# A change to a kernel

A Trainium2 kernel in raw Bass. Each change is traced through the code before it is run; then its result is given, and at the end why.

## The inputs

The reference program's inputs, by name, type and shape:

~~~text
x: float32 [32, 100, 128]
ctx_1024: float32 [32, 1444, 128]
mask_BxS2_bf1: bool [32, 1444]
g_xattn: float32 [2]
g_ffn: float32 [2]
L0_xattn_Wq1: float32 [128, 128]
L0_xattn_Wk1: float32 [128, 128]
L0_xattn_Wv1: float32 [128, 128]
L0_xattn_Wq2: float32 [128, 128]
L0_xattn_Wk2: float32 [128, 128]
L0_xattn_Wv2: float32 [128, 128]
L0_xattn_fc1_w: float32 [128, 128]
L0_xattn_fc1_b: float32 [128]
L0_xattn_fc2_w: float32 [128, 128]
L0_xattn_fc2_b: float32 [128]
L0_xattn_ln1_g: float32 [128]
L0_xattn_ln1_b: float32 [128]
L0_xattn_ln2_g: float32 [128]
L0_xattn_ln2_b: float32 [128]
L0_xattn_ln3_g: float32 [128]
L0_xattn_ln3_b: float32 [128]
L0_ffn_w_gate: float32 [512, 128]
L0_ffn_w_up: float32 [512, 128]
L0_ffn_w_down: float32 [128, 512]
L1_xattn_Wq: float32 [128, 128]
L1_xattn_bq: float32 [128]
L1_xattn_Wk: float32 [128, 128]
L1_xattn_bk: float32 [128]
L1_xattn_Wv: float32 [128, 128]
L1_xattn_bv: float32 [128]
L1_xattn_Wo: float32 [128, 128]
L1_xattn_bo: float32 [128]
L1_ffn_Wq: float32 [128, 128]
L1_ffn_bq: float32 [128]
L1_ffn_Wk: float32 [128, 128]
L1_ffn_bk: float32 [128]
L1_ffn_Wv: float32 [128, 128]
L1_ffn_bv: float32 [128]
L1_ffn_Wo: float32 [128, 128]
L1_ffn_bo: float32 [128]
L1_ffn_gW: float32 [128, 8]
L1_ffn_gb: float32 [8]
L1_ffn_W1: float32 [8, 128, 256]
L1_ffn_b1: float32 [8, 256]
L1_ffn_W2: float32 [8, 256, 128]
L1_ffn_b2: float32 [8, 128]
L1_ffn_ln1_g: float32 [128]
L1_ffn_ln1_b: float32 [128]
L1_ffn_ln2_g: float32 [128]
L1_ffn_ln2_b: float32 [128]
~~~

## The kernel

This version passes the check below. Parts that the changes do not touch are left out, as marked.

~~~python
from contextlib import ExitStack
import concourse.bass as bass
from concourse import mybir
F32 = mybir.dt.float32
F32R = mybir.dt.float32r
BF16 = mybir.dt.bfloat16
U8 = mybir.dt.uint8
U32 = mybir.dt.uint32
ALU = mybir.AluOpType
ACT = mybir.ActivationFunctionType
AX = mybir.AxisListType
D = 128
T = 100
S = 1444
BATCH = 32
GROUP = 4
GROUPS = BATCH // GROUP
TG = GROUP * T
# ... lines 19 to 21 left out
KT = -(-S // D)
REST = S - (KT - 1) * D
CHUNK = 482
SPAD = 3 * CHUNK
# ... lines 26 to 29 left out
INNER = 512
# ... lines 31 to 34 left out
ROUND = 12582912.0
# ... lines 36 to 40 left out
TILES_ROW = 6
LEFT = 32
# ... lines 43 to 47 left out
A_NORMS, A_TURNS, UNITS = 6, 5, BATCH // GROUP
C_NORMS, C_TURNS = 3, 3
# ... lines 50 to 56 left out
CCOL = {n: i for i, n in enumerate(CNAMES)}
# ... lines 58 to 70 left out
Q_PARTS = ((0, 136), (136, 132), (268, 132))
# ... lines 72 to 83 left out
moe_g_ready moe_h_ready moe_y_psum os_ready out_ready out_scaled r_used sub_ready u_ready w_ready w_stored
wo_psum x_ready xb_ready xin_ready yT_psum yT_ready y_back_psum y_ready y_scaled
""".split()
A_SIGNALS = """
# ... lines 88 to 94 stand in the diff
        def sb(name, shape, dt=F32):
            return ctx.enter_context(nc.sbuf_tensor(name, shape, dt))
        def dram(name, shape):
            return nc.dram_tensor(name, shape, F32, kind="Internal").ap()
        def places(name, count):
            return [ctx.enter_context(nc.semaphore(f"{name}{p}")) for p in range(count)]
        t = Shared()
        t.sem = {n: ctx.enter_context(nc.semaphore(n)) for n in SIGNALS}
        t.ct_loaded, t.ks_loaded = places("ct_loaded", 2), places("ks_loaded", 2)
        t.att_stored = places("att_stored", GROUP)
        t.qrow_loaded, t.mask_loaded = places("qrow_loaded", 2), places("mask_loaded", 2)
        t.psum = ctx.enter_context(nc.psum_tensor("psum", [D, 8, 512], F32))
        pen_dram = dram("pen_scratch", [BATCH, S])
        x1 = dram("x1_scratch", [T, BATCH, D])
# ... lines 109 to 119 left out
        t.tanhs = sb("tanhs", [T, 4])
        t.ones = sb("ones", [D, D])
        t.cut_row = sb("cut_row", [1, D], BF16)
        t.xbq = sb("xbq", [D, 8])
        t.carrier = sb("carrier", [1, 1])
        t.ident = t.K[:, K_ID:K_ID + D]
        t.mask16 = t.K[:, K_M16:K_M16 + HEADS]
        def w(name):
            return t.W[:, WCOL[name]:WCOL[name] + D]
        def col(name):
            return t.C[:, CCOL[name]:CCOL[name] + 1]
        def row(name):
            return t.R[:, RROW[name]:RROW[name] + D].unsqueeze(1).to_broadcast([T, GROUP, D])
        def bank(b, rows=D, cols=512, at=0):
            return t.psum[0:rows, b, at:at + cols]
        def tok_bank(b):
            return t.psum[0:T, b, :].rearrange("p (j d) -> p j d", j=GROUP)
        def ts_(j, n=T):
            return slice(j * n, (j + 1) * n)
        def linker(dve, chain):
            state = {"n": 0, "base": 0}
            def link(ins, plain=False):
                state["n"] += 1
                ins.then_inc(chain, 1)
                dve.wait_ge(chain, state["base"] + state["n"])
                if plain:
                    nc.vector.memset(t.carrier[:, :], 0.0)
            return link, state
        t.w, t.col, t.row, t.bank, t.tok_bank, t.ts_, t.linker = w, col, row, bank, tok_bank, ts_, linker
# ... lines 149 to 152 left out
def setup(nc, t, mask, wpack, cpack, rpack, kpack, b2, wgu, pen_dram):
    with ExitStack() as ctx:
        sem, wscale = t.sem, t.wscale
# ... lines 156 to 185 left out
        def _(pe):
            mm = nc.tensor.matmul
# ... lines 188 to 194 left out
        def _(dve):
            v = nc.vector
            link, state = t.linker(dve, sem["setup_chain"])
            ts = v.tensor_scalar
# ... lines 199 to 214 left out
def stage_a(nc, t, x, ctxn, ctxt, x1, h3t):
    with ExitStack() as ctx:
        def sb(name, shape, dt=F32):
            return ctx.enter_context(nc.sbuf_tensor("a_" + name, shape, dt))
        psum, K, wscale, tanhs, ident = t.psum, t.K, t.wscale, t.tanhs, t.ident
        w, col, row, bank, tok_bank = t.w, t.col, t.row, t.bank, t.tok_bank
# ... lines 221 to 223 left out
        sem = {n: nc.alloc_semaphore(name=n) for n in A_SIGNALS}
        ct_loaded, cn_loaded, x_loaded = places("a_ct_loaded", 3), places("a_cn_loaded", 3), places("a_x_loaded", UNITS)
        var, rstd_ready, shifted, normed = (places(n, A_NORMS) for n in ("a_var", "a_rstd", "a_shifted", "a_normed"))
        turned, tokT = places("a_turned", A_TURNS), places("a_tokT", A_TURNS)
        x1_stored, h3t_stored = places("x1_stored", 4), places("h3t_stored", 2)
        XIN = sb("XIN", [T, UNITS, GROUP, D])
        Y = sb("Y", [T, UNITS, GROUP, D])
        RT = sb("RT", [D, UNITS, TG])
        CT = sb("CT", [D, 3, SPAD])
        CN = sb("CN", [D, 3, KT, D])
        P = sb("P", [D, 2 * SPAD + 2 * KT * T])
        H = sb("H", [T, 3, GROUP, D])
# ... lines 236 to 242 stand in the diff
        HQT = sb("HQT", [D, 2, TG], BF16)
        AQ = sb("AQ", [T, 2, INNER])
        AQT = sb("AQT", [D, 2, TG], BF16)
# ... lines 246 to 252 left out
        sm = sb("sm", [T, 2, 12, GROUP])
        rsum = sb("rsum", [T, BATCH])
        peak = sb("peak", [T, 2, 2])
# ... lines 256 to 262 stand in the diff
        consts = sb("consts", [T, 3])
        bias2 = sb("bias2", [T, D])
        PJ = P[0:T, 0:2 * SPAD].rearrange("p (m k) -> p m k", m=2)
        PTA = P[:, 2 * SPAD:].rearrange("p (m k t) -> p m k t", m=2, k=KT)
        RT1 = P[:, 0:2 * TG].rearrange("p (m c) -> p m c", m=2)
        VS = P[0:T, 2 * TG:2 * TG + 2 * INNER].rearrange("p (m j d) -> p m j d", m=2, j=GROUP)
# ... lines 269 to 278 stand in the diff
                for step, lag in steps:
                    if 0 <= tick - lag < UNITS:
                        step(tick - lag)
        @block.sync
        def _(sp):
            def load_ctx(m):
                sp.dma_start(CT[:, m % 3, 0:S], ctxt[m]).then_inc(ct_loaded[m % 3], 16)
                sp.dma_start(CN[:, m % 3, 0:KT - 1, :],
                             ctxn[m][0:(KT - 1) * D, :].rearrange("(k p) d -> p k d", p=D)).then_inc(cn_loaded[m % 3], 16)
                sp.dma_start(CN[0:REST, m % 3, KT - 1, :], ctxn[m][(KT - 1) * D:S, :]).then_inc(cn_loaded[m % 3], 16)
            for u in range(UNITS):
                sp.dma_start(XIN[:, u, :, :], x[:, u * GROUP:(u + 1) * GROUP, :]).then_inc(x_loaded[u], 16)
            sp.wait_ge(sem["a_cleared"], 1)
            for m in range(BATCH):
                if m >= 3:
                    sp.wait_ge(sem["z2T_psum"], m - 2)
                load_ctx(m)
# ... lines 296 to 302 stand in the diff
            for place in range(4):
                sp.wait_ge(x1_stored[place], 16 * UNITS // 4)
            for place in range(2):
                sp.wait_ge(h3t_stored[place], 16 * UNITS // 2)
        @block.gpsimd
        def _(pool):
# ... lines 309 to 312 left out
            pl.tensor_tensor(bias2[:, :], t.R[:, RROW["ln2b"]:RROW["ln2b"] + D], t.R[:, RROW["fc2b"]:RROW["fc2b"] + D], ALU.add)
# ... lines 314 to 316 left out
            def rstd(k):
                def step(u):
                    pool.wait_ge(var[k], u + 1)
                    pl.tensor_tensor(rs[:, k, u % 2, :], ve[:, k, u % 2, :], half[:, :], ALU.pow).then_inc(rstd_ready[k], 1)
                    pool.wait_ge(rstd_ready[k], u + 1)
                    pl.tensor_tensor(nb[:, k, u % 2, :], vm[:, k, u % 2, :], rs[:, k, u % 2, :], ALU.mult).then_inc(shifted[k], 1)
                return step
            def gain1(u):
                pool.wait_ge(normed[1], u + 1)
                pl.tensor_tensor(Y[:, u, :, :], Y[:, u, :, :], row("ln1g"), ALU.mult).then_inc(sem["scaled1"], 1)
                pool.wait_ge(sem["scaled1"], u + 1)
                pl.tensor_tensor(Y[:, u, :, :], Y[:, u, :, :], row("ln1b"), ALU.add).then_inc(sem["y1_ready"], 1)
# ... lines 329 to 347 stand in the diff
                def step(u):
                    p = u % 2
                    act.wait_ge(shifted[k], u + 1)
                    for j in range(GROUP):
                        last = nc.scalar.activation(dst(u)[:, j, :], src(u)[:, j, :], ACT.Identity,
                                                    scale=rs[:, k, p, j:j + 1], bias=nb[:, k, p, j:j + 1])
                    last.then_inc(normed[k], 1)
                return step
            def turned0(u):
                act.wait_ge(turned[0], u + 1)
                nc.scalar.copy(HT[:, u % 2, :], bank(0, D, TG)).then_inc(tokT[0], 1)
# ... lines 359 to 361 left out
            def exponent1(u):
                p = u % 2
                act.wait_ge(sem["sm1_ready"], u + 1)
                for j in range(GROUP):
                    last = nc.scalar.activation(E1[:, p, j, :], E1[:, p, j, :], ACT.Exp, scale=DK_SCALE,
                                                bias=sm[:, p, 1, j:j + 1], accum_out=sm[:, p, 2, j:j + 1])
# ... lines 368 to 370 left out
                nc.scalar.copy(RT[:, u, :], bank(7, D, TG)).then_inc(sem["rT2_ready"], 1)
# ... lines 372 to 374 left out
                act.wait_ge(sem["v1_psum"], u + 1)
                nc.scalar.copy(VS[:, u % 2, :, :], tok_bank(2)).then_inc(sem["v1_ready"], 1)
            def weights1(u):
                act.wait_ge(sem["e1T_psum"], u + 1)
                nc.scalar.copy(E1T[:, u % 2, :], bank(5, T, TG)).then_inc(sem["e1T_ready"], 1)
# ... lines 380 to 382 left out
            def cut_row(m):
                act.wait_ge(sem["len2_ready"], m + 1)
                if m:
                    act.wait_ge(sem["s2m_psum"], m)
                nc.scalar.activation(prow[:, :], key_pos[:, :], ACT.Relu, bias=zsum[:, m % 2:m % 2 + 1]).then_inc(sem["row_ready"], 1)
            def probabilities(m):
# ... lines 389 to 396 stand in the diff
                if r == 0 and m >= 2:
                    act.wait_ge(sem["z2T_psum"], m - 1)
                if r < 2:
                    nc.scalar.copy(PTA[:, m % 2, 4 * r:4 * r + 4, :],
                                   bank(6 + r, D, TG).rearrange("p (k t) -> p k t", k=4)).then_inc(sem["pT_ready"], 1)
# ... lines 402 to 425 stand in the diff
            def turned4(u):
                act.wait_ge(turned[4], u + 1)
                if u >= 2:
                    act.wait_ge(h3t_stored[u % 2], 16 * (u // 2))
                nc.scalar.copy(HOUT[:, u % 2, :], bank(0, D, TG)).then_inc(sem["hout_ready"], 1)
            def gate(j):
                def step(u):
                    m = u * GROUP + j
                    act.wait_ge(sem["gu_psum"], m + 1)
                    act.wait_ge(sem["factors_ready"], u + 1)
                    nc.scalar.activation(EG[:, m % 8, :], bank(4 + 2 * (m % 2), T, INNER), ACT.Silu,
                                         scale=sm[:, u % 2, 6, j:j + 1]).then_inc(sem["eg_ready"], 1)
                return step
            def quantised(j):
                def step(u):
                    m = u * GROUP + j
                    act.wait_ge(sem["inner_ready"], u + 1)
                    nc.scalar.activation(AQ[:, m % 2, :], EG[:, m % 8, :], ACT.Identity, scale=sm[:, u % 2, 10, j:j + 1],
                                         bias=consts[:, 2:3]).then_inc(sem["aq_ready"], 1)
                return step
            def inner_turned(j):
                def step(u):
                    m = u * GROUP + j
                    act.wait_ge(sem["aqT_psum"], m + 1)
                    if m >= 2:
# ... lines 451 to 463 stand in the diff
            def turn(b, src, signal):
                for j in range(GROUP):
                    last = nc.tensor.transpose(bank(b, D, T, j * T), src[:, j, :], ident[0:T, 0:T])
                last.then_inc(signal, 1)
            def lengths(u):
                pe.wait_ge(sem["len1_ready"], u + 1)
                mm(bank(3 + u % 2, T, GROUP, TG), t.ones[0:1, 0:T], len1[:, u % 2, :], start=True, stop=True).then_inc(sem["len1_psum"], 1)
# ... lines 471 to 474 left out
                pe.wait_ge(sem["y1_ready"], u + 1)
                if u:
                    pe.wait_ge(sem["rT2_ready"], u)
# ... lines 478 to 481 left out
                    pe.wait_ge(sem["v1_ready"], u)
# ... lines 483 to 485 left out
                last.then_inc(sem["v1_psum"], 1)
# ... lines 487 to 499 left out
                    pe.wait_ge(sem["sm1_ready"], u - 1)
# ... lines 501 to 503 left out
            def weigh1(u):
                pe.wait_ge(sem["e1T_ready"], u + 1)
                pe.wait_ge(sem["v1_ready"], u + 1)
                if u:
                    pe.wait_ge(var[1], u)
                for j in range(GROUP):
                    last = mm(bank(6, T, D, j * D), E1T[:, u % 2, t.ts_(j)], VS[:, u % 2, j, :], start=True, stop=True)
# ... lines 511 to 597 stand in the diff
                    mm(bank(b, T), HQT[:, u % 2, t.ts_(j)], t.wq_int[:, 0:INNER], start=True, stop=True)
                    mm(bank(b + 1, T), HQT[:, u % 2, t.ts_(j)], t.wq_int[:, INNER:2 * INNER], start=True, stop=True)\
                        .then_inc(sem["gu_psum"], 1)
                return step
            def down(j):
                def step(u):
# ... lines 604 to 607 left out
                    for c in range(4):
                        x_ = nc.tensor.transpose(bank(3, D, T, c * T), AQ[:, m % 2, c * D:(c + 1) * D], ident[0:T, 0:T])
                    x_.then_inc(sem["aqT_psum"], 1)
                    if j == 0 and u:
                        pe.wait_ge(var[5], u)
                    pe.wait_ge(sem["aqT_ready"], m + 1)
                    for c in range(4):
                        x_ = mm(bank(2, T, D, j * D), AQT[:, m % 2, t.ts_(c)],
# ... lines 616 to 625 stand in the diff
            v = nc.vector
            link, state = t.linker(dve, sem["a_chain"])
            ts = v.tensor_scalar
            dve.wait_ge(sem["a_cleared"], 1)
            ts(consts[:, 0:1], wscale[0:T, 3:4], 0.5, None, ALU.mult)
            ts(consts[:, 1:2], wscale[0:T, 5:6], tanhs[:, 2:3], None, ALU.mult)
            link(v.memset(consts[:, 2:3], ROUND))
            def moments(k, u, src):
# ... lines 634 to 650 left out
            def mask_scores(u):
# ... lines 652 to 662 left out
                ts(s[:, 1, :], s[:, 0, :], -DK_SCALE, None, ALU.mult).then_inc(sem["sm1_ready"], 1)
            def residual1(u):
                p = u % 2
                dve.wait_ge(sem["z1_psum"], u + 1)
                link(v.reciprocal(sm[:, p, 2, :], sm[:, p, 2, :]))
                for j in range(GROUP):
                    last = v.scalar_tensor_tensor(out=U[:, p, j, :], in0=tok_bank(6)[:, j, :], scalar=sm[:, p, 2, j:j + 1],
                                                  in1=H[:, u % 3, j, :], op0=ALU.mult, op1=ALU.add)
# ... lines 671 to 719 stand in the diff
            def inner(j):
                def step(u):
                    m = u * GROUP + j
                    s = sm[:, u % 2, :, :]
# ... lines 724 to 729 left out
                    link(v.tensor_reduce(s[:, 8, j:j + 1], E, AX.X, ALU.max, apply_absolute_value=True))
                return step
            def scale_inner(u):
                s = sm[:, u % 2, :, :]
                link(ts(s[:, 9, :], s[:, 8, :], 1e-5, 1.0 / 127.0, ALU.max, ALU.mult))
# ... lines 735 to 750 stand in the diff
QUERY_SLOTS = (((0, 0), (1, 0), (2, 0), (3, 5)), ((4, 0), (5, 5)), ((6, 0),), ())
def main_maxima():
    used, mains = [0, 0], []
# ... lines 754 to 769 left out
    after = not last or j + 2 < GROUP
# ... lines 771 to 794 left out
def stage_b(nc, t, ctxt, mask, pen_dram, h3t, att):
    with ExitStack() as ctx:
        def sb(name, shape, dt=F32):
            return ctx.enter_context(nc.sbuf_tensor("b_" + name, shape, dt))
        sem, psum, K, W, xbq = t.sem, t.psum, t.K, t.W, t.xbq
        w, col, bank, ts_ = t.w, t.col, t.bank, t.ts_
        HT = sb("HT", [D, TG])
# ... lines 802 to 805 left out
        CT = sb("CT", [D, 2, SPAD])
# ... lines 807 to 849 left out
        def _(sp):
# ... lines 851 to 864 left out
            def stack_maxima(g, j):
                sp.wait_ge(sem["nm_ready"], g * GROUP + (j + 1))
                for r, part in enumerate((NMH, NML)):
                    rows = slice(MAX_ROW + 4 * r, MAX_ROW + 4 * r + ROW + 1, ROW)
# ... lines 869 to 910 left out
        def _(pool):
# ... lines 912 to 941 left out
            def divide(g, j):
# ... lines 943 to 952 left out
                bias = t.C[:, CCOL["xv0"]:CCOL["xv0"] + 2].unsqueeze(2).to_broadcast([D, 2, 2 * T])
# ... lines 954 to 1227 left out
        def sb(name, shape, dt=F32):
            return ctx.enter_context(nc.sbuf_tensor("c_" + name, shape, dt))
        def places(name, count):
            return [ctx.enter_context(nc.semaphore(f"{name}{p}")) for p in range(count)]
        psum, K, tanhs, ident = t.psum, t.K, t.tanhs, t.ident
        w, col, row, bank, tok_bank = t.w, t.col, t.row, t.bank, t.tok_bank
        sem = {n: ctx.enter_context(nc.semaphore(n)) for n in C_SIGNALS}
        var, rstd_ready, shifted, normed = (places(n, C_NORMS) for n in ("c_var", "c_rstd", "c_shifted", "c_normed"))
        turned, tokT = places("c_turned", C_TURNS), places("c_tokT", C_TURNS)
        loaded, stored, g_loaded = places("c_loaded", 2), places("c_stored", 2), places("c_g_loaded", 2)
        XIN = sb("XIN", [T, 2, GROUP, D])
        AIN = sb("AIN", [D, 2, TG])
        X = sb("X", [T, UNITS, GROUP, D])
        Y = sb("Y", [T, UNITS, GROUP, D])
        YT = sb("YT", [D, UNITS, TG])
        H = sb("H", [T, 3, GROUP, D])
        HT = sb("HT", [D, TG])
# ... lines 1245 to 1252 left out
        U = sb("U", [T, 2, GROUP, D])
        U2 = sb("U2", [T, 2, GROUP, D])
        U3 = sb("U3", [T, 2, GROUP, D])
# ... lines 1256 to 1262 left out
        rows = sb("rows", [T, 3, D])
        peak = sb("peak", [T, 2, 8])
# ... lines 1265 to 1267 left out
        sm = sb("sm", [T, 2, 2, GROUP])
# ... lines 1269 to 1275 left out
        SLOTS = 2 * GROUP
# ... lines 1277 to 1327 left out
            def rstd(k, u):
                pool.wait_ge(var[k], u + 1)
                pl.tensor_tensor(rs[:, k, u % 2, :], ve[:, k, u % 2, :], half[:, :], ALU.pow).then_inc(rstd_ready[k], 1)
# ... lines 1331 to 1385 left out
            def normalise(k, u, src, dst):
                p = u % 2
                act.wait_ge(shifted[k], u + 1)
                for j in range(GROUP):
                    last = nc.scalar.activation(dst[:, j, :], src[:, j, :], ACT.Identity, scale=rs[:, k, p, j:j + 1],
                                                bias=nb[:, k, p, j:j + 1])
                last.then_inc(normed[k], 1)
# ... lines 1393 to 1421 left out
            def keep(k):
                act.wait_ge(sem["fpT_psum"], k + 1)
                if k >= 2:
                    act.wait_ge(sem["fo_psum"], k - 1)
                nc.scalar.copy(PT[:, k % 2, :, :], psum[0:T, 4:6, 0:TG]).then_inc(sem["fpT_ready"], 1)
# ... lines 1427 to 1436 left out
            def turned2(u):
                act.wait_ge(turned[2], u + 1)
                nc.scalar.copy(YT[:, u, :], bank(7, D, TG)).then_inc(tokT[2], 1)
# ... lines 1440 to 1447 left out
            def rectify(n):
                u, e = divmod(n, EXPERTS)
                for f in range(2):
                    act.wait_ge(sem["moe_h_psum"], 2 * n + f + 1)
                    if f == 0 and n >= 2:
                        act.wait_ge(sem["moe_y_psum"], n - 1)
                    c = CB1 + 2 * e + f
                    nc.scalar.activation(HE[:, n % 2, f, :], bank((2 * n + f) % 4, D, TG), ACT.Relu,
                                         bias=t.C[:, c:c + 1]).then_inc(sem["moe_h_ready"], 1)
# ... lines 1457 to 1516 left out
            def turn(src, signal):
                for j in range(GROUP):
                    last = nc.tensor.transpose(bank(7, D, T, j * T), src[:, j, :], ident[0:T, 0:T])
                last.then_inc(signal, 1)
# ... lines 1521 to 1616 left out
            def outer(u):
                pe.wait_ge(tokT[1], u + 1)
                pe.wait_ge(sem["fu_ready"], min((u + 1) * GROUP + 1, BATCH))
                project(7, OT, w("fo"), sem["wo_psum"])
            def turn2(u):
                pe.wait_ge(sem["y_ready"], u + 1)
                if u + 2 < UNITS:
                    pe.wait_ge(sem["fv_ready"], u + 3)
                elif u < LAST:
                    pe.wait_ge(sem["r_used"], u + 1)
                else:
                    pe.wait_ge(sem["r_used"], UNITS)
                turn(Y[:, u], turned[2])
            def gate(u):
                pe.wait_ge(tokT[2], u + 1)
                pe.wait_ge(sem["fu_ready"], min((u + 2) * GROUP, BATCH))
                project(7, YT[:, u], t.W[:, WGATE:WGATE + EXPERTS], sem["gate_psum"], EXPERTS)
# ... lines 1634 to 1730 left out
            def moments(k, u, src):
                p = u % 2
                for j in range(GROUP):
                    last = v.bn_stats(stats_[:, k, p, j, :], src[:, j, :])
                link(last, plain=True)
                for j in range(GROUP):
                    last = v.bn_aggr(mv[:, k, p, j, :], stats_[:, k, p, j, :])
                link(last)
                ts(ve[:, k, p, :], mv[:, k, p, :, 1], EPS, None, ALU.add).then_inc(var[k], 1)
# ... lines 1740 to 1904 left out
        stack, bias = np.zeros((D, D), f), np.zeros(D, f)
# ... lines 1906 to 1914 left out
    cols = {"fc1": a["L0_xattn_fc1_b"], "xq": a["L1_xattn_bq"][row_dims], "xk": a["L1_xattn_bk"][row_dims], "xv0": bv[0].reshape(D), "xv1": bv[1].reshape(D),
            "fq": a["L1_ffn_bq"], "fk": a["L1_ffn_bk"], "fv": a["L1_ffn_bv"]}
    cpack = np.stack([cols[n] for n in CNAMES] + list(a["L1_ffn_b1"].reshape(FT, D)) + bq, axis=1)
    rows = {"ln1g": a["L0_xattn_ln1_g"], "ln1b": a["L0_xattn_ln1_b"], "ln2g": a["L0_xattn_ln2_g"], "ln2b": a["L0_xattn_ln2_b"],
            "ln3g": a["L0_xattn_ln3_g"], "ln3b": a["L0_xattn_ln3_b"], "fc2b": a["L0_xattn_fc2_b"], "xbo": a["L1_xattn_bo"],
            "fbo": a["L1_ffn_bo"], "fln1g": a["L1_ffn_ln1_g"], "fln1b": a["L1_ffn_ln1_b"],
            "fln2g": a["L1_ffn_ln2_g"], "fln2b": a["L1_ffn_ln2_b"]}
# ... lines 1922 to 1929 left out
    row = p % ROW
# ... lines 1931 to 1958 left out
~~~

## The check

Each version is built for the chip and then run in the instruction-level simulator with its race detector on. The run must end, and the outputs must be finite and agree with the reference within bounds. A version can fail by a data race, a semaphore race, a deadlock, NaN or inf, wrong values, a read of memory that it has not written, or a refusal by the build. The simulator fills memory that was never written with NaN and refuses most reads of bytes that still belong to an earlier tile.

## Change 1, to the kernel above

~~~diff
--- before.py
+++ after.py
@@ -88,7 +88,7 @@
 a_chain a_cleared a_out_ready aqT_psum aqT_ready aq_ready down_psum e1T_psum e1T_ready e1_ready e2_ready eg_ready
 f1_psum f1_ready f2_psum factors_ready gu_psum gu_used hout_ready inner_ready len1_psum len1_ready len2_ready
 max2_ready pT_psum pT_ready quant_ready r2_psum rT2_ready rT_ready r_psum row_ready s1_psum s2_psum s2m_psum scaled1
-scaled2 scaled3 sm1_ready v1_psum v1_ready y1_ready y2_ready y3_ready yb_ready z1_psum z2T_psum z2T_ready z2_psum
+scaled2 scaled3 sm1_ready v1_psum v1_ready y1_ready y2_ready y3_ready z1_psum z2T_psum z2T_ready z2_psum
 """.split()
 def build(nc, x, ctxn, ctxt, mask, wpack, cpack, rpack, kpack, w1, w2, b2, wgu, out):
     with ExitStack() as ctx:
@@ -236,7 +236,7 @@
         U = sb("U", [T, 2, GROUP, D])
         HT = sb("HT", [D, 2, TG])
         HT2 = sb("HT2", [D, 2, TG])
-        Y2 = sb("Y2", [T, 2, GROUP, D])
+        Y3 = sb("Y3", [T, 2, GROUP, D])
         YB = sb("YB", [T, 2, GROUP, D])
         UQ = sb("UQ", [T, 2, GROUP, D])
         U5 = sb("U5", [T, 2, GROUP, D])
@@ -256,7 +256,7 @@
         len1 = sb("len1", [1, 2, GROUP])
         zeros = sb("zeros", [1, 2, 4])
         zsum = sb("zsum", [1, 2])
-        nz = sb("nz", [1, 3, CHUNK], BF16)
+        nz = sb("nz", [1, 3, 512], BF16)
         prow = sb("prow", [1, SPAD], BF16)
         key_pos = sb("key_pos", [1, SPAD])
         half = sb("half", [T, GROUP])
@@ -269,10 +269,19 @@
         E1 = P[0:T, 1824:1824 + 2 * TG].rearrange("p (m j k) -> p m j k", m=2, j=GROUP)
         E1T = P[0:T, 2624:2624 + 2 * TG].rearrange("p (m c) -> p m c", m=2)
         EG = CN[0:T, :, :, :].rearrange("p a b c -> p (a b c)")[:, 0:8 * INNER].rearrange("p (m c) -> p m c", m=8)
-        flat = CT[0:T, :, :].rearrange("p a b -> p (a b)")
-        X = flat[:, 0:4 * INNER].rearrange("p (m j d) -> p m j d", m=4, j=GROUP)
-        U3 = flat[:, 4 * INNER:6 * INNER].rearrange("p (m j d) -> p m j d", m=2, j=GROUP)
-        Y3 = flat[:, 6 * INNER:8 * INNER].rearrange("p (m j d) -> p m j d", m=2, j=GROUP)
+        SLOTS = BATCH + 2 * (UNITS + 3)
+        def due(s, lag):
+            u, rest = divmod(s - lag, GROUP)
+            return u - 1 if rest == 0 and 1 <= u <= UNITS else None
+        def hop(s, rows, cols):
+            return bank(5 if s < BATCH else 1, rows, cols)
+        def hop_tokens(s):
+            return tok_bank(5 if s < BATCH else 1)
+        def chunks(m):
+            parts = [(c, 2 * (m % 2) + c, min(512, SPAD - 512 * c)) for c in range(3)]
+            return parts if m % 2 == 0 else parts[1:] + parts[:1]
+        def all_scores(m):
+            return psum[0:T, 2 * (m % 2):2 * (m % 2) + 3, :].rearrange("p b c -> p (b c)")[:, 0:SPAD]
         block = ctx.enter_context(nc.Block())
         def ticks(steps, count):
             for tick in range(count):
@@ -296,7 +305,7 @@
             for u in range(UNITS + 1):
                 if u < UNITS:
                     sp.wait_ge(sem["a_out_ready"], u + 1)
-                    sp.dma_start(x1[:, u * GROUP:(u + 1) * GROUP, :], X[:, u % 4, :, :]).then_inc(x1_stored[u % 4], 16)
+                    sp.dma_start(x1[:, u * GROUP:(u + 1) * GROUP, :], XIN[:, u, :, :]).then_inc(x1_stored[u % 4], 16)
                 if u:
                     sp.wait_ge(sem["hout_ready"], u)
                     sp.dma_start(h3t[:, (u - 1) * TG:u * TG], HOUT[:, (u - 1) % 2, :]).then_inc(h3t_stored[(u - 1) % 2], 16)
@@ -329,19 +338,30 @@
             def gain2(u):
                 p = u % 2
                 pool.wait_ge(normed[2], u + 1)
-                pl.tensor_tensor(Y2[:, p, :, :], Y2[:, p, :, :], row("ln2g"), ALU.mult).then_inc(sem["scaled2"], 1)
+                if u >= 2:
+                    pool.wait_ge(var[3], u - 1)
+                pl.tensor_tensor(Y[:, u, :, :], Y[:, u, :, :], row("ln2g"), ALU.mult).then_inc(sem["scaled2"], 1)
                 pool.wait_ge(sem["scaled2"], u + 1)
-                pl.tensor_tensor(U[:, p, :, :], Y2[:, p, :, :], row("ln2b"), ALU.add).then_inc(sem["y2_ready"], 1)
-                pl.tensor_tensor(YB[:, p, :, :], Y2[:, p, :, :], bias2[:, :].unsqueeze(1).to_broadcast([T, GROUP, D]), ALU.add)\
-                    .then_inc(sem["yb_ready"], 1)
+                pl.tensor_tensor(YB[:, p, :, :], Y[:, u, :, :], bias2[:, :].unsqueeze(1).to_broadcast([T, GROUP, D]), ALU.add)
+                pl.tensor_tensor(Y[:, u, :, :], Y[:, u, :, :], row("ln2b"), ALU.add).then_inc(sem["y2_ready"], 1)
             def gain3(u):
                 p = u % 2
                 pool.wait_ge(normed[3], u + 1)
                 pl.tensor_tensor(Y3[:, p, :, :], Y3[:, p, :, :], row("ln3g"), ALU.mult).then_inc(sem["scaled3"], 1)
                 pool.wait_ge(sem["scaled3"], u + 1)
                 pl.tensor_tensor(Y3[:, p, :, :], Y3[:, p, :, :], row("ln3b"), ALU.add).then_inc(sem["y3_ready"], 1)
+            def front(s):
+                for lag, step in ((1, rstd(2)), (6, rstd(3)), (2, gain2), (7, gain3), (8, rstd(4))):
+                    if due(s, lag) is not None:
+                        step(due(s, lag))
             ticks(((rstd(0), 0), (gain1, 3), (rstd(1), 2)), UNITS + 3)
-            ticks(((gain3, 1), (rstd(2), 0), (rstd(4), 1), (gain2, 0), (rstd(5), 3), (rstd(3), 0)), UNITS + 3)
+            for m in range(BATCH):
+                front(m)
+            for tick in range(UNITS + 3):
+                front(BATCH + 2 * tick)
+                if 2 <= tick < UNITS + 2:
+                    rstd(5)(tick - 2)
+                front(BATCH + 2 * tick + 1)
         @block.scalar
         def _(act):
             def normalise(k, src, dst):
@@ -389,8 +409,7 @@
                 act.wait_ge(sem["max2_ready"], m + 1)
                 if m >= 2:
                     act.wait_ge(sem["pT_psum"], (m - 1) * 3)
-                nc.scalar.activation(PJ[:, m % 2, :].rearrange("p (c k) -> p c k", c=3),
-                                     psum[0:T, 3 * (m % 2):3 * (m % 2) + 3, 0:CHUNK], ACT.Exp,
+                nc.scalar.activation(PJ[:, m % 2, :], all_scores(m), ACT.Exp,
                                      scale=DK_SCALE, bias=peak[:, m % 2, 1:2], accum_out=rsum[:, m:m + 1]).then_inc(sem["e2_ready"], 1)
             def keep(m, r):
                 act.wait_ge(sem["pT_psum"], m * 3 + r + 1)
@@ -402,24 +421,40 @@
                 else:
                     nc.scalar.copy(PTA[:, m % 2, 8:11, :], bank(6, D, 3 * T).rearrange("p (k t) -> p k t", k=3))
                     nc.scalar.copy(PTA[0:REST, m % 2, 11, :], bank(6, REST, T, 3 * T)).then_inc(sem["pT_ready"], 1)
+            def result(m):
+                act.wait_ge(sem["z2T_psum"], m + 1)
+                nc.scalar.copy(RT[:, m // GROUP, t.ts_(m % GROUP)], bank(7, D, T, TG)).then_inc(sem["z2T_ready"], 1)
+            def turned2(s, u):
+                act.wait_ge(turned[2], u + 1)
+                nc.scalar.copy(HT[:, u % 2, :], hop(s - 1, D, TG)).then_inc(tokT[2], 1)
+            def rectify(s, u):
+                act.wait_ge(sem["f1_psum"], u + 1)
+                nc.scalar.activation(HT2[:, u % 2, :], hop(s, D, TG), ACT.Relu, bias=col("fc1")).then_inc(sem["f1_ready"], 1)
+            def front_start(s):
+                if due(s, 4) is not None:
+                    turned2(s, due(s, 4))
+            def front_middle(s):
+                if due(s, 4) is not None:
+                    rectify(s, due(s, 4))
+                if due(s, 9) is not None:
+                    normalise(4, lambda u: XIN[:, u], lambda u: Y[:, u])(due(s, 9))
+                if due(s, 2) is not None:
+                    normalise(2, lambda u: Y[:, u], lambda u: Y[:, u])(due(s, 2))
+                if due(s, 7) is not None:
+                    normalise(3, lambda u: U[:, u % 2], lambda u: Y3[:, u % 2])(due(s, 7))
             cut_row(0)
             probabilities(0)
             for m in range(BATCH):
+                front_start(m)
                 keep(m, 0)
-                keep(m, 1)
                 if m + 1 < BATCH:
                     cut_row(m + 1)
+                keep(m, 1)
                 keep(m, 2)
-                act.wait_ge(sem["z2T_psum"], m + 1)
-                nc.scalar.copy(RT[:, m // GROUP, t.ts_(m % GROUP)], bank(7, D, T, TG)).then_inc(sem["z2T_ready"], 1)
+                front_middle(m)
                 if m + 1 < BATCH:
                     probabilities(m + 1)
-            def turned2(u):
-                act.wait_ge(turned[2], u + 1)
-                nc.scalar.copy(HT[:, u % 2, :], bank(0, D, TG)).then_inc(tokT[2], 1)
-            def rectify(u):
-                act.wait_ge(sem["f1_psum"], u + 1)
-                nc.scalar.activation(HT2[:, u % 2, :], bank(0, D, TG), ACT.Relu, bias=col("fc1")).then_inc(sem["f1_ready"], 1)
+                result(m)
             def turned3(u):
                 act.wait_ge(turned[3], u + 1)
                 nc.scalar.activation(HQT[:, u % 2, :], bank(0, D, TG), ACT.Copy, bias=-ROUND).then_inc(tokT[3], 1)
@@ -451,13 +486,30 @@
                         act.wait_ge(sem["down_psum"], m - 1)
                     nc.scalar.activation(AQT[:, m % 2, :], bank(3, D, TG), ACT.Copy, bias=-ROUND).then_inc(sem["aqT_ready"], 1)
                 return step
-            ticks(((normalise(3, lambda u: U3[:, u % 2], lambda u: Y3[:, u % 2]), 1),
-                   (quantised(0), 3), (quantised(1), 3), (inner_turned(0), 3), (quantised(2), 3), (inner_turned(1), 3),
-                   (quantised(3), 3), (inner_turned(2), 3), (turned4, 4),
-                   (normalise(2, lambda u: U[:, u % 2], lambda u: Y2[:, u % 2]), 0),
-                   (inner_turned(3), 3), (normalise(4, lambda u: X[:, u % 4], lambda u: H[:, u % 3]), 1),
-                   (gate(2), 2), (turned2, 0), (rectify, 0), (gate(3), 2), (turned3, 1), (gate(0), 1),
-                   (normalise(5, lambda u: X[:, u % 4], lambda u: U5[:, u % 2]), 3), (gate(1), 1)), UNITS + 4)
+            for tick in range(UNITS + 3):
+                s = BATCH + 2 * tick
+                def at(step, lag):
+                    if 0 <= tick - lag < UNITS:
+                        step(tick - lag)
+                front_start(s)
+                at(quantised(0), 2)
+                at(quantised(1), 2)
+                at(inner_turned(0), 2)
+                front_middle(s)
+                at(quantised(2), 2)
+                at(inner_turned(1), 2)
+                at(quantised(3), 2)
+                at(inner_turned(2), 2)
+                front_start(s + 1)
+                at(turned4, 3)
+                at(inner_turned(3), 2)
+                at(gate(2), 1)
+                front_middle(s + 1)
+                at(gate(3), 1)
+                at(turned3, 0)
+                at(gate(0), 0)
+                at(normalise(5, lambda u: XIN[:, u], lambda u: U5[:, u % 2]), 2)
+                at(gate(1), 0)
         @block.tensor
         def _(pe):
             mm = nc.tensor.matmul
@@ -511,87 +563,119 @@
                 last.then_inc(sem["z1_psum"], 1)
             ticks(((lengths, 1), (turn0, 0), (turn1, 3), (project1, 0), (rotate2, 3), (turn_weights, 1), (scores1, 0),
                    (weigh1, 1)), UNITS + 3)
-            def scores(m):
+            def score(m, part):
                 u, j = divmod(m, GROUP)
-                if m < 2:
-                    pe.wait_ge(sem["rT2_ready"], UNITS)
-                else:
-                    pe.wait_ge(sem["e2_ready"], m - 1)
-                pe.wait_ge(ct_loaded[m % 3], (m // 3 + 1) * 16)
-                for c in range(3):
-                    mm(bank(3 * (m % 2) + c, T, CHUNK), RT[:, u, t.ts_(j)], CT[:, m % 3, c * CHUNK:(c + 1) * CHUNK],
-                       start=True, stop=True).then_inc(sem["s2_psum"], 1)
+                c, b, size = chunks(m)[part]
+                if part == 0:
+                    if m < 2:
+                        pe.wait_ge(sem["rT2_ready"], UNITS)
+                    else:
+                        pe.wait_ge(sem["e2_ready"], m - 1)
+                    pe.wait_ge(ct_loaded[m % 3], (m // 3 + 1) * 16)
+                if part == 2 and m:
+                    pe.wait_ge(sem["e2_ready"], m)
+                mm(bank(b, T, size), RT[:, u, t.ts_(j)], CT[:, m % 3, 512 * c:512 * c + size],
+                   start=True, stop=True).then_inc(sem["s2_psum"], 1)
             def cut(m):
                 pe.wait_ge(sem["row_ready"], m + 1)
-                for c in range(3):
-                    last = mm(bank(3 * (m % 2) + c, T, CHUNK), t.cut_row[:, 0:T],
-                              prow[:, c * CHUNK:(c + 1) * CHUNK], start=False, stop=True, skip_group_check=True)
+                for c, b, size in chunks(m):
+                    last = mm(bank(b, T, size), t.cut_row[:, 0:T], prow[:, 512 * c:512 * c + size],
+                              start=False, stop=True, skip_group_check=True)
                 last.then_inc(sem["s2m_psum"], 1)
+            def turn_keys(m, r):
+                if r == 1 and m:
+                    pe.wait_ge(sem["z2T_ready"], m)
+                if r == 2:
+                    pe.wait_ge(sem["pT_ready"], m * 3 + 1)
+                for k in range(4 * r, 4 * r + 4):
+                    rows = D if k < KT - 1 else REST
+                    x_ = nc.tensor.transpose(bank(6 + r % 2, rows, T, (k % 4) * T), PJ[:, m % 2, k * D:k * D + rows],
+                                             ident[0:T, 0:T])
+                x_.then_inc(sem["pT_psum"], 1)
             def weigh(m, first, last):
                 for k in range(first, last):
                     rows = D if k < KT - 1 else REST
                     x_ = mm(bank(7, D, T, TG), CN[0:rows, m % 3, k, :], PTA[0:rows, m % 2, k, :],
                             start=(k == 0), stop=(k == KT - 1))
                 return x_
-            scores(0)
+            def values2(s, u):
+                pe.wait_ge(sem["z2T_ready"], (u + 1) * GROUP)
+                if u:
+                    pe.wait_ge(sem["f1_ready"], u)
+                for j in range(GROUP):
+                    last = mm(hop_tokens(s)[:, j, :], RT[:, u, t.ts_(j)], w("v2"), start=True, stop=True)
+                last.then_inc(sem["z2_psum"], 1)
+            def turn2(s, u):
+                pe.wait_ge(sem["y2_ready"], u + 1)
+                if u:
+                    pe.wait_ge(var[3], u)
+                for j in range(GROUP):
+                    last = nc.tensor.transpose(hop(s, D, TG)[:, t.ts_(j)], Y[:, u, j, :], ident[0:T, 0:T])
+                last.then_inc(turned[2], 1)
+            def hidden(s, u):
+                pe.wait_ge(tokT[2], u + 1)
+                mm(hop(s, D, TG), w("fc1"), HT[:, u % 2, :], start=True, stop=True).then_inc(sem["f1_psum"], 1)
+            def outer(s, u):
+                pe.wait_ge(sem["f1_ready"], u + 1)
+                pe.wait_ge(var[2], min(u + 2, UNITS))
+                for j in range(GROUP):
+                    last = mm(hop_tokens(s)[:, j, :], HT2[:, u % 2, t.ts_(j)], w("fc2"), start=True, stop=True)
+                last.then_inc(sem["f2_psum"], 1)
+            def first_hop(s):
+                if due(s, 4) is not None:
+                    hidden(s, due(s, 4))
+            def second_hop(s):
+                if due(s, 0) is not None:
+                    values2(s, due(s, 0))
+                if due(s, 3) is not None:
+                    turn2(s, due(s, 3))
+                if due(s, 5) is not None:
+                    outer(s, due(s, 5))
+            for part in range(3):
+                score(0, part)
             cut(0)
+            score(1, 0)
+            score(1, 1)
             for m in range(BATCH):
+                pe.wait_ge(sem["e2_ready"], m + 1)
                 if m + 1 < BATCH:
-                    scores(m + 1)
-                pe.wait_ge(sem["e2_ready"], m + 1)
-                for r in range(3):
-                    if r == 1 and m:
-                        pe.wait_ge(sem["z2T_ready"], m)
-                    if r == 2:
-                        pe.wait_ge(sem["pT_ready"], m * 3 + 1)
-                    for k in range(4 * r, 4 * r + 4):
-                        rows = D if k < KT - 1 else REST
-                        x_ = nc.tensor.transpose(bank(6 + r % 2, rows, T, (k % 4) * T), PJ[:, m % 2, k * D:k * D + rows],
-                                                 ident[0:T, 0:T])
-                    x_.then_inc(sem["pT_psum"], 1)
+                    score(m + 1, 2)
+                turn_keys(m, 0)
+                turn_keys(m, 1)
+                first_hop(m)
+                if m + 2 < BATCH:
+                    score(m + 2, 0)
+                    score(m + 2, 1)
+                turn_keys(m, 2)
+                if m + 1 < BATCH:
+                    cut(m + 1)
                 pe.wait_ge(cn_loaded[m % 3], (m // 3 + 1) * 32)
                 pe.wait_ge(sem["pT_ready"], m * 3 + 2)
                 weigh(m, 0, 8)
-                if m + 1 < BATCH:
-                    cut(m + 1)
                 pe.wait_ge(sem["pT_ready"], m * 3 + 3)
                 weigh(m, 8, KT).then_inc(sem["z2T_psum"], 1)
-            def values2(u):
-                pe.wait_ge(sem["z2T_ready"], (u + 1) * GROUP)
-                if u:
-                    pe.wait_ge(var[3], u)
-                for j in range(GROUP):
-                    last = mm(bank(1, T, D, j * D), RT[:, u, t.ts_(j)], w("v2"), start=True, stop=True)
-                last.then_inc(sem["z2_psum"], 1)
-            def turn2(u):
-                pe.wait_ge(sem["y2_ready"], u + 1)
-                if u >= 4:
-                    pe.wait_ge(sem["hout_ready"], u - 3)
-                elif u >= 2:
-                    pe.wait_ge(tokT[3], u - 1)
-                turn(0, U[:, u % 2], turned[2])
-            def hidden(u):
-                pe.wait_ge(tokT[2], u + 1)
-                mm(bank(0, D, TG), w("fc1"), HT[:, u % 2, :], start=True, stop=True).then_inc(sem["f1_psum"], 1)
-            def outer(u):
-                pe.wait_ge(sem["f1_ready"], u + 1)
-                for j in range(GROUP):
-                    last = mm(bank(1, T, D, j * D), HT2[:, u % 2, t.ts_(j)], w("fc2"), start=True, stop=True)
-                last.then_inc(sem["f2_psum"], 1)
+                second_hop(m)
             def turn3(u):
                 pe.wait_ge(sem["quant_ready"], u + 1)
-                if u + 1 < UNITS:
-                    pe.wait_ge(sem["f1_ready"], u + 2)
+                if u:
+                    pe.wait_ge(tokT[3], u)
+                if u >= 3:
+                    pe.wait_ge(sem["hout_ready"], u - 2)
                 turn(0, UQ[:, u % 2], turned[3])
             def turn4(u):
                 pe.wait_ge(normed[5], u + 1)
                 pe.wait_ge(tokT[3], min(u + 3, UNITS))
+                if u:
+                    pe.wait_ge(sem["hout_ready"], u)
                 turn(0, U5[:, u % 2], turned[4])
             def gate_up(j):
                 def step(u):
                     m = u * GROUP + j
                     if j == 0:
                         pe.wait_ge(tokT[3], u + 1)
+                    if m == 0:
+                        pe.wait_ge(tokT[2], UNITS - 1)
+                        pe.wait_ge(sem["z2T_ready"], BATCH)
                     if m >= 2:
                         pe.wait_ge(sem["gu_used"], m - 1)
                     b = 4 + 2 * (m % 2)
@@ -616,10 +700,25 @@
                                 t.wq_int[:, 2 * INNER + c * D:2 * INNER + (c + 1) * D], start=(c == 0), stop=(c == 3))
                     x_.then_inc(sem["down_psum"], 1)
                 return step
-            values2(0)
-            ticks(((turn4, 4), (down(0), 3), (down(1), 3), (down(2), 3), (down(3), 3), (gate_up(2), 2), (turn2, 0),
-                   (gate_up(3), 2), (hidden, 0), (outer, 0), (turn3, 1), (gate_up(0), 1), (gate_up(1), 1),
-                   (lambda u: values2(u), -1)), UNITS + 4)
+            for tick in range(UNITS + 3):
+                s = BATCH + 2 * tick
+                def at(step, lag):
+                    if 0 <= tick - lag < UNITS:
+                        step(tick - lag)
+                at(turn4, 3)
+                first_hop(s)
+                at(down(0), 2)
+                at(down(1), 2)
+                second_hop(s)
+                at(down(2), 2)
+                at(down(3), 2)
+                first_hop(s + 1)
+                at(gate_up(2), 1)
+                at(gate_up(3), 1)
+                second_hop(s + 1)
+                at(turn3, 0)
+                at(gate_up(0), 0)
+                at(gate_up(1), 0)
             pe.wait_ge(sem["hout_ready"], UNITS)
         @block.vector
         def _(dve):
@@ -671,49 +770,66 @@
                 link(last)
                 moments(1, u, U[:, p])
             ticks(((enter, 0), (lengths, 1), (mask_scores, 1), (residual1, 2)), UNITS + 2)
-            for m in range(BATCH):
-                b = 3 * (m % 2)
-                for c in range(3):
-                    dve.wait_ge(sem["s2_psum"], m * 3 + c + 1)
-                    last = ts(nz[:, c, :], psum[0:1, b + c, 0:CHUNK], 0.0, None, ALU.is_equal, ALU.add,
-                              accum_out=zeros[:, m % 2, c:c + 1])
-                link(last)
+            def count(m, part):
+                c, b, size = chunks(m)[part]
+                dve.wait_ge(sem["s2_psum"], m * 3 - (m > 0) + part + 1 if part < 2 else 3 * m + 3 + 2 * (0 < m < BATCH - 1))
+                return ts(nz[:, c, 0:size], psum[0:1, b, 0:size], 0.0, None, ALU.is_equal, ALU.add,
+                          accum_out=zeros[:, m % 2, c:c + 1])
+            def length(m):
                 v.tensor_reduce(zsum[:, m % 2:m % 2 + 1], zeros[:, m % 2, :], AX.X, ALU.add).then_inc(sem["len2_ready"], 1)
+            def top(m):
                 dve.wait_ge(sem["s2m_psum"], m + 1)
-                link(v.tensor_reduce(peak[:, m % 2, 0:1], psum[0:T, b:b + 3, 0:CHUNK], AX.XY, ALU.max))
+                link(v.tensor_reduce(peak[:, m % 2, 0:1], all_scores(m), AX.X, ALU.max))
                 ts(peak[:, m % 2, 1:2], peak[:, m % 2, 0:1], -DK_SCALE, None, ALU.mult).then_inc(sem["max2_ready"], 1)
-            def residual2(u):
-                p = u % 2
+            def residual2(s, u):
                 dve.wait_ge(sem["z2_psum"], u + 1)
                 mine = rsum[:, u * GROUP:(u + 1) * GROUP]
                 link(v.reciprocal(mine, mine))
                 for j in range(GROUP):
-                    last = v.scalar_tensor_tensor(out=U[:, p, j, :], in0=tok_bank(1)[:, j, :], scalar=mine[:, j:j + 1],
+                    last = v.scalar_tensor_tensor(out=Y[:, u, j, :], in0=hop_tokens(s - 1)[:, j, :], scalar=mine[:, j:j + 1],
                                                   in1=Y[:, u, j, :], op0=ALU.mult, op1=ALU.add)
                 link(last)
-                moments(2, u, U[:, p])
-            def residual3(u):
+                moments(2, u, Y[:, u])
+            def residual3(s, u):
                 p = u % 2
                 dve.wait_ge(sem["f2_psum"], u + 1)
-                dve.wait_ge(sem["yb_ready"], u + 1)
-                link(v.tensor_tensor(U3[:, p, :, :], tok_bank(1), YB[:, p, :, :], ALU.add))
-                moments(3, u, U3[:, p])
-            def outcome(u):
-                p = u % 4
+                dve.wait_ge(sem["y2_ready"], u + 1)
+                link(v.tensor_tensor(U[:, p, :, :], hop_tokens(s - 1), YB[:, p, :, :], ALU.add))
+                moments(3, u, U[:, p])
+            def outcome(s, u):
                 dve.wait_ge(sem["y3_ready"], u + 1)
-                if u >= 4:
-                    dve.wait_ge(x1_stored[p], 16 * (u // 4))
-                link(v.scalar_tensor_tensor(out=X[:, p, :, :], in0=Y3[:, u % 2, :, :], scalar=tanhs[:, 0:1], in1=XIN[:, u, :, :],
+                link(v.scalar_tensor_tensor(out=XIN[:, u, :, :], in0=Y3[:, u % 2, :, :], scalar=tanhs[:, 0:1], in1=XIN[:, u, :, :],
                                             op0=ALU.mult, op1=ALU.add))
-                moments(4, u, X[:, p])
+                moments(4, u, XIN[:, u])
+            def front(s):
+                for lag, step in ((8, outcome), (1, residual2), (6, residual3)):
+                    if due(s, lag) is not None:
+                        step(s, due(s, lag))
+            for part in range(3):
+                last = count(0, part)
+            link(last)
+            length(0)
+            top(0)
+            count(1, 0)
+            count(1, 1)
+            for m in range(BATCH):
+                if m + 1 < BATCH:
+                    link(count(m + 1, 2))
+                    length(m + 1)
+                front(m)
+                if m + 1 < BATCH:
+                    top(m + 1)
+                if m + 2 < BATCH:
+                    count(m + 2, 0)
+                    count(m + 2, 1)
             def quantise(u):
                 s = sm[:, u % 2, :, :]
                 dve.wait_ge(normed[4], u + 1)
-                link(v.tensor_reduce(s[:, 4, :], H[:, u % 3, :, :], AX.X, ALU.max, apply_absolute_value=True))
+                link(v.tensor_reduce(s[:, 4, :], Y[:, u, :, :], AX.X, ALU.max, apply_absolute_value=True))
                 link(ts(s[:, 4, :], s[:, 4, :], 1e-5, 1.0 / 127.0, ALU.max, ALU.mult))
                 link(v.reciprocal(s[:, 5, :], s[:, 4, :]))
                 for j in range(GROUP):
-                    last = ts(UQ[:, u % 2, j, :], H[:, u % 3, j, :], s[:, 5, j:j + 1], ROUND, ALU.mult, ALU.add)
+                    last = ts(UQ[:, u % 2, j, :], Y[:, u, j, :], s[:, 5, j:j + 1], ROUND, ALU.mult, ALU.add)
                 last.then_inc(sem["quant_ready"], 1)
                 ts(s[:, 6, :], s[:, 4, :], wscale[0:T, 3:4], None, ALU.mult)
                 ts(s[:, 7, :], s[:, 4, :], wscale[0:T, 4:5], None, ALU.mult).then_inc(sem["factors_ready"], 1)
@@ -735,16 +851,27 @@
                 ts(s[:, 11, :], s[:, 9, :], consts[:, 1:2], None, ALU.mult)
                 v.reciprocal(s[:, 10, :], s[:, 9, :]).then_inc(sem["inner_ready"], 1)
             def leave(u):
-                p = u % 4
                 dve.wait_ge(sem["down_psum"], (u + 1) * GROUP)
                 for j in range(GROUP):
-                    last = v.scalar_tensor_tensor(out=X[:, p, j, :], in0=tok_bank(2)[:, j, :], scalar=sm[:, u % 2, 11, j:j + 1],
-                                                  in1=X[:, p, j, :], op0=ALU.mult, op1=ALU.add)
+                    last = v.scalar_tensor_tensor(out=XIN[:, u, j, :], in0=tok_bank(2)[:, j, :], scalar=sm[:, u % 2, 11, j:j + 1],
+                                                  in1=XIN[:, u, j, :], op0=ALU.mult, op1=ALU.add)
                 last.then_inc(sem["a_out_ready"], 1)
                 dve.wait_ge(sem["a_out_ready"], u + 1)
-                moments(5, u, X[:, p])
-            ticks(((residual2, 0), (outcome, 1), (inner(0), 2), (inner(1), 2), (leave, 3),
-                   (quantise, 1), (inner(2), 2), (residual3, 0), (inner(3), 2), (scale_inner, 2)), UNITS + 3)
+                moments(5, u, XIN[:, u])
+            for tick in range(UNITS + 3):
+                s = BATCH + 2 * tick
+                def at(step, lag):
+                    if 0 <= tick - lag < UNITS:
+                        step(tick - lag)
+                front(s)
+                at(inner(0), 1)
+                at(inner(1), 1)
+                at(leave, 2)
+                at(quantise, 0)
+                front(s + 1)
+                at(inner(2), 1)
+                at(inner(3), 1)
+                at(scale_inner, 1)
     nc.clear_and_free_semaphores(nc.allocated_since(ours))
     nc.all_engine_barrier()
 MAIN_TILES = ((9, 2, 2), (10, 2, 2), (11, 2, 2), (0, 2, 2), (1, 2, 1), (2, 1, 2), (3, 2, 1), (4, 1, 2), (5, 2, 1), (6, 1, 2), (7, 1, 1))
~~~

### Trace

1. The diff in order.
   - Signals: `yb_ready` goes.
   - Buffers: `Y2` becomes `Y3` (same shape); `nz` rows grow from 482 to 512 BF16; the `X`, `U3`, `Y3` views of `CT` go.
   - Helpers: `due`, `hop` (bank 5, then bank 1), `chunks`, `all_scores`.
   - Sync: stores `x1` from `XIN`.
   - Pool: `gain2` works in `Y`, and `front(s)` replaces the ticks.
   - Scalar: `all_scores` feeds the exponent; `result`, `front_start` and `front_middle` interleave.
   - Tensor: `scores` becomes `score(m, part)`; hops share bank 5 or 1; the tail is rewritten.
   - Vector: `count`, `length`, `top`, `front`; quantise reads `Y`; outcome writes `XIN`.

2. Space. `Y3` replaces `Y2` byte for byte. `nz` grows by 3 x 30 x 2 = 180 bytes on a partition. The full sum is not printed, and the growth is small.

3. `chunks`, with SPAD = 1446, gives sizes 512, 512, 422. Even m: (c0,b0), (c1,b1), (c2,b2). Odd m: b = 2 + c, rotated to (c1,b3), (c2,b4), (c0,b2). Each matmul is at most 512 fp32 in one bank. `all_scores` reads 1446 contiguous columns from bank 0 or bank 2, inside three banks. Chunk c goes to base bank + c, so key order is kept. The shapes agree.

4. Is bank 2, shared by m and m+1, overwritten early? `if part == 2 and m: pe.wait_ge(sem["e2_ready"], m)`: score(1,2) needs the exponent of m=0 done, and that exponent follows `max2_ready`, hence the peak read. For banks 0 and 1, score(2,0) waits `e2_ready` 1. For score(3,0) the wait is `e2_ready` 2. The shared bank is guarded.

5. Which value does each score give `s2_psum`? Tensor order: score(0,0), (0,1), (0,2) give 1, 2, 3. Then `cut(0)`, then `score(1, 0)` gives 4 and `score(1, 1)` gives 5. Trip m=0: score(1,2) gives 6, (2,0) 7, (2,1) 8. Trip m=1: (2,2) 9, (3,0) 10, (3,1) 11. So part p of m is increment 3m + p + 1 throughout.

6. What does `count` wait for? `m * 3 - (m > 0) + part + 1 if part < 2 else 3 * m + 3 + 2 * (0 < m < BATCH - 1)`. m=0: 1, 2, 3, right. m=1 part 0: 3 - 1 + 0 + 1 = 3, while the producer is increment 4. m=1 part 1: 4, while the producer is 5. m=2 parts 0, 1: 6, 7 against 7, 8. m=31: 93 - 1 + 1 = 93 against 94. Every m > 0 is one short in the first two parts.

7. Does another wait close the middle trips? On Vector, `top(m + 1)` precedes `count(m + 2, 0)` and waits `s2m_psum` m+2. That increment is on the last matmul of `cut(m + 1)`, which the tensor queue issues after score(m+2,0) and (m+2,1) of the same trip. The Trainium skill's tensor engine page states that matmuls start and complete in program order, so these scores have landed. From m=2 on the short wait is harmless.

8. Does the same cover m=1? Vector's prologue is `top(0)`, then `count(1, 0)`, `count(1, 1)`. `top(0)` waits `s2m_psum` 1, given by `cut(0)`. The tensor queue issues `cut(0)` before `score(1, 0)`. So after `top(0)`, `s2_psum` is guaranteed only to be 3, and the wait for 3 passes at once. Score(1,0) may still be held by `ct_loaded[1]` or running. `count(1, 0)` reads `psum[0:1, 3, 0:512]` while score(1,0) writes bank 3, partitions 0 to 99.

9. Could Scalar or another path order them? Between `top(0)` and `count(1, 0)` the only waits are the chain link and this count. `e2_ready` is not waited on by Vector there, and score(1,0) waits nothing from Vector that would put it after the read. `count(1, 1)` waits 4, the end of score(1,0), while score(1,1) is 5 and writes bank 4. Both reads are unordered against their writes. Same bank and same quadrant, one tensor write and one vector read: the PSUM page of the Trainium skill calls this a collision as well. This is a data race.

10. Do the over-long waits of part 2 deadlock? count(1,2) waits 8; tensor trip 0 reaches score(2,1) without `cut(1)`, needing `e2_ready` 1 and loaded context 2 only. In middle trips turn_keys(m,1) needs `z2T_ready` m from result(m-1), and `hidden` needs `tokT[2]` from `front_start(m)`, ahead of `cut_row(m + 1)` on Scalar. m=30 waits 95, reached by score(31,1); m=31 waits 96. No cycle here.

11. The hops. `due(s, lag)` gives u at s = lag + 4(u+1). values2(7) falls at s=32 in bank 1 and waits `z2T_ready` 32 and `f1_ready` 7, so rectify(6), also s=32, has finished with that bank. outer(6) at s=33 waits `var[2]` 8, after residual2(7) read bank 1. turn2(6) at s=31 writes bank 5; `turned2` at 32 reads hop(31), bank 5. The consumers name the right banks.

12. `YB` lost its own signal. `y2_ready` sits on the next Pool instruction, and `residual3` waits for it. The lanes and partitions are the same, and each Q7 core works through its own share in order, with completion needing all eight. The in-place `Y` update after the `YB` read stays within each core's own partitions. Reuse of `YB` is held by `var[3]` u-1. This likely closes.

13. `EG` overlies `CN`: gate_up's first trip waits `z2T_ready` 32, and `gate` waits `gu_psum`, so the overlay starts after the last weigh. The same `z2T_ready` wait, with `tokT[2]` 7, frees banks 4 to 7.

14. Weighing: the build has nothing visible to refuse, and the waits show no hang. The missing order of step 8 is present on every schedule, because no semaphore joins score(1,0) to count(1,0) nor score(1,1) to count(1,1). Wrong counts for m=1 would be a later effect of the same fault, and only on unlucky timing. The forecast is a data race on PSUM banks 3 and 4, just after the first peak of the second phase.

Verdict before the run: it fails with a data race (chance of passing: 8 in 100).

### Result

The version failed with a data race.

~~~text
PsumBankConflict: PSUM bank conflict (core 0): DVE READ(psum) and the earlier PE WRITE(psum) both use PSUM bank 3, partitions 0-31, and nothing orders them: the earlier instruction is PE instruction #226 and engine DVE is only synchronized with PE instructions through #225.
Prior Instruction I-2153 :  PE Matmult wait:S[a_ct_loaded1]>=16 out=[dt.float32@psum_set+1536:[[4096, 100], [1, 512]]] in=[dt.float32@a_CT_set+1958:[[4338, 128], [1, 512]], dt.float32@a_RT_set+100:[[3200, 128], [1, 100]]] start_tensor_calc=True stop_tensor_calc=True tile_size=(128, 128) tile_position=(0, 0)  update:S[s2_psum]++1
Current Instruction I-4576 : DVE TensorScalarPtr wait:S[s2_psum]>=3 out=[dt.bfloat16@a_nz_set+512:[[1536, 1], [1, 512]], dt.float32@a_zeros_set+5:[[8, 1], [1, 1]]] in=[dt.float32@psum_set+1536:[[4096, 1], [1, 512]], 0] op0=AluOpType.is_equal reverse0=False op1=AluOpType.add reverse1=False apply_transpose=False is_tensor_scalar_addr=False is_scalar_tensor_tensor=False is_tensor_tensor_scan=False negate_second_output=False 
~~~

## Trying a fix

Steps 6, 8 and 9 found this. PE #226 (I-2153) is score(1,0), increment 4, writing bank 3 once `a_ct_loaded1` is 16. DVE I-4576 is `count(1, 0)`, passing at `s2_psum` 3, synchronised through #225, `cut(0)`. Each count must wait for its own score, 3m + part + 1.

~~~diff
--- before.py
+++ after.py
@@ -773,5 +773,5 @@
             def count(m, part):
                 c, b, size = chunks(m)[part]
-                dve.wait_ge(sem["s2_psum"], m * 3 - (m > 0) + part + 1 if part < 2 else 3 * m + 3 + 2 * (0 < m < BATCH - 1))
+                dve.wait_ge(sem["s2_psum"], m * 3 + part + 1)
                 return ts(nz[:, c, 0:size], psum[0:1, b, 0:size], 0.0, None, ALU.is_equal, ALU.add,
                           accum_out=zeros[:, m % 2, c:c + 1])
~~~

Tensor issues the scores in the order 3m + part + 1, so the waits for m=1 become 4 and 5 and cover banks 3 and 4. Part 2 then waits 3m + 3, its own score, which can only release Vector earlier; `cut` still waits on `row_ready` behind that count, so its write stays after the read. No wait gets beyond an issued score, so no deadlock arises. The remaining risk is a second fault in the new hops or tail, or in left-out lines. Chance of passing: 85 in 100.

The patched version passed the check.

The run confirms that exact waits order `count` after its own score, and no second fault showed; the patched version was not run on a chip. The patch cures the fault and keeps the whole reordering. The shorter part 2 waits came along in the same line and were not tested alone. They give up only order that was not needed, since part 2's count still waits for its own score and `cut(m)` still follows that count through `row_ready`.

## Why change 1 failed

The deciding rule comes from the code and the message: a reader must wait for the increment of the matmul that it reads, or for a signal that can come only after that matmul has completed. Before the change the wait was `m * 3 + c + 1`, which named each chunk's own matmul. From m=2 on, `top(m - 1)` hides the short count.

A chip could be harmed too, if the read came before the write had ended: a collision can return wrong data, and apart from that nothing stops the read from finding old bytes.

The trace in hindsight. The forecast was right. Steps 6 and 8 decided it, and both hold.

Step 10 is loose where it says that reaching `score(2,1)` takes "`e2_ready` 1 and loaded context 2 only": on the in-order tensor queue `score(1, 0)` must also have passed its wait for `ct_loaded[1]`. The absence of a cycle stands.

The patched version settles, for the simulator, the doubts on hops, `YB` and the `EG` overlay. It also shortens the part 2 waits (6 instead of 8 for m=1), so it does not run the over-long waits of step 10, and their freedom from deadlock rests on the code alone. The bank 4 pair is not named by the message. Step 2 leaned on a space total that is not printed.

To carry over. When the instructions that increment a shared semaphore are moved or split across loop trips, number each increment of the shared semaphore afresh and compare every `wait_ge` with it. Take the prologue trips apart, since another wait that covers a short count in the steady loop may be absent there.
